# A change to a kernel

A Trainium2 kernel in raw Bass. Each change is traced through the code before it is run; then its result is given, and at the end why.

## The inputs

The reference program's inputs, by name, type and shape:

~~~text
x: float32 [8, 1024, 256]
adj: float32 [8, 1024, 1024]
nodemask: float32 [8, 1024]
L0_gnn_Wqk: float32 [256, 512]
L0_gnn_Wv: float32 [256, 256]
L1_gnn_Wq: float32 [256, 256]
L1_gnn_bq: float32 [256]
L1_gnn_Wk: float32 [256, 256]
L1_gnn_bk: float32 [256]
L1_gnn_Wv: float32 [256, 256]
L1_gnn_bv: float32 [256]
L1_gnn_Wo: float32 [256, 256]
L1_gnn_bo: float32 [256]
L2_gnn_W1: float32 [512, 256]
L2_gnn_b1: float32 [512]
L2_gnn_gamma: float32 [512]
L2_gnn_beta: float32 [512]
L2_gnn_W2: float32 [256, 512]
L2_gnn_b2: float32 [256]
L3_gnn_Wq_w: float32 [256, 256]
L3_gnn_Wq_b: float32 [256]
L3_gnn_Wk_w: float32 [256, 256]
L3_gnn_Wk_b: float32 [256]
L3_gnn_Wv_w: float32 [256, 256]
L3_gnn_Wv_b: float32 [256]
~~~

## The kernel

This version passes the check below. Parts that the changes do not touch are left out, as marked.

~~~python
from contextlib import ExitStack
import concourse.bass as bass
from concourse import mybir
F32 = mybir.dt.float32
F32R = mybir.dt.float32r
ALU = mybir.AluOpType
ACT = mybir.ActivationFunctionType
AX = mybir.AxisListType
P = 128
HALF = 512
EPS = 1e-5
LOWEST = -3.0e38
TINY = 1.2e-38
HEAD_ORDER = (3, 7, 0, 4, 1, 5, 2, 6)
class Signal:
    def __init__(self, sem, per):
        self.sem, self.per = sem, per
    def __call__(self, b, n):
        return self.sem, b * self.per + n
def build_program(nc, x_in, adj_in, mask_in, wqkT0, wv0, w1attn, bq1, bk1, bv1, bo1,
                  w1T, b1, gamma, beta, w2T, b2, w3attn, bq3, bk3, bv3, out):
    B, N, D = x_in.shape
    NT = N // P
    DT = D // P
    NH = N // HALF
    TPH = HALF // P
    HID = w1T.shape[1]
    FT = HID // P
    HEADS = 8
    HD = D // HEADS
    HPG = P // HD
    GROUPS = HEADS // HPG
    UNITS = NT * HEADS
    BOTH = 4
    PTS = 8
    ZS = 3
    ORDER = HEAD_ORDER
    SCORE_SCALE = 2.0 * float(HD) ** -0.5
    W_SCALE = 1.0 / float(D) ** 0.5
    ctx = ExitStack()
    with ctx:
        def sb(name, shape, dt=F32, scope=ctx):
            return scope.enter_context(nc.sbuf_tensor(name, shape, dt))
        def signal(name, per):
            return Signal(ctx.enter_context(nc.semaphore(name)), per)
# ... lines 46 to 65 left out
        mask16 = sb("mask16", [P, NT])
# ... lines 67 to 71 left out
        sw = sb("sw", [P, 4, NT])
        s1 = sb("s1", [P, 8])
# ... lines 74 to 78 left out
        dn = sb("dn", [P, 4, NT])
# ... lines 80 to 83 left out
        def region(*layouts):
            got = []
            for i, layout in enumerate(layouts):
                with ExitStack() as scope:
                    got.append([sb(n if i == 0 else f"{n}_{i}", s, d, scope) for n, s, d in layout])
            sizes = [sum(_bytes(s) for _, s, _ in layout) for layout in layouts]
            sb(f"region_{layouts[0][0][0]}", [P, max(sizes) // 4])
            return got
        def _bytes(shape):
            n = 4
            for s in shape[1:]:
                n *= s
            return n
# ... lines 97 to 99 left out
        HW = D + 2
# ... lines 101 to 110 left out
        h, hT, mh, G = a0
        qS, kS = a1
        _, HT, Uh, Ul, A2T = a2
        _, _, t3T, v3, _, W3, W3v, M3 = a3
# ... lines 115 to 128 left out
        PT, Z = p1b
# ... lines 130 to 132 left out
        P3, E3 = p3
# ... lines 134 to 139 left out
        (v,), (W1h, W2g), (xn,) = r1, r2, r3
        Wq1, Wk1, Wv1 = (W1[:, i] for i in range(3))
        ps = ctx.enter_context(nc.psum_tensor("ps", [P, 8, HALF], F32))
# ... lines 143 to 168 left out
        hs = signal("hs", 3 * NT)
        hT_ps = signal("hT_ps", 3 * 2 * DT)
        hTs = signal("hTs", 3 * 2 * DT)
        aT_ps = signal("aT_ps", NT * NH)
        aT_act = signal("aT_act", NT * NH // 2)
        aT_dve = signal("aT_dve", NT * NH // 2)
        g_ps = signal("g_ps", NT)
        gs = signal("gs", NT)
        mhs = signal("mhs", NT)
        agg_ps = signal("agg_ps", NT)
        wrs = signal("wrs", NT)
        chain = signal("chain", 9)
        wm_bc = signal("wm_bc", 1)
        wmT_ps = signal("wmT_ps", 1)
        nwms = signal("nwms", 1)
        es = signal("es", 1)
        esum_ps = signal("esum_ps", 1)
        V_ps = signal("V_ps", NT)
# ... lines 187 to 242 left out
        x2f = signal("x2f", NT)
        m3_ps = signal("m3_ps", 1)
        m3s = signal("m3s", 1)
# ... lines 246 to 257 left out
        NW = 7 + 6 + 4
        def stand(engine, waited):
            engine.sem_inc(waited.sem, 1)
        INVERT, SPREAD, COPY, WEIGH, NORMALISE, PROJECT, ADD = 4, 5, 6, 6, 9, 10, 11
        PARTS = (3, 3, 2)
        STEPS = UNITS + HEADS + 2
        def group_due(u, lag):
            g, rest = divmod(u - lag, HPG)
            return g if rest == 0 and 0 <= g < NT * GROUPS else None
        def tile_due(u, lag):
            g = group_due(u, lag)
            return g // GROUPS if g is not None and g % GROUPS == GROUPS - 1 else None
        TBANKS = 3
# ... lines 271 to 276 left out
        def turn_bank(use):
            return 4 + turns.index(use) % TBANKS
        def evacuates_both(u):
            return u % BOTH == BOTH - 1
        def by_act(u):
            return u + 1 + (u + 1) // BOTH
        def by_dve(u):
            return u + 1 - (u + 1) // BOTH
        KQ = ((0, 0, 0), (0, 0, 1), (0, 1, 0), (1, 0, 0), (1, 0, 1), (0, 1, 1), (1, 1, 0), (1, 1, 1))
        K_DONE, Q0_DONE = 5, 6
        def last_of(n):
            return n // (GROUPS * NH), n // NH % GROUPS, n % NH
        def bank(t):
            return (4 + t) % NT
        def after(l, s):
            return NH * l + s + 1
        def rows(t):
            return slice(t * P, (t + 1) * P)
        def half(n):
            return slice(n * HALF, (n + 1) * HALF)
        def stacked(engine, b, u):
            if u == 0:
                for j in range(HPG - 1):
                    engine.wait_ge(*kS_in[j](b, 64))
            if u == PTS // 2:
                for s in range(NH):
                    for j in range(HPG - 1):
                        engine.wait_ge(*qS_in[s][j](b, 64))
        def heads_of(t):
            return t[:, :].rearrange("p (a n) -> p a n", n=P)
# ... lines 307 to 309 left out
            def load(dst, src):
                sp.dma_start(dst, src).then_inc(weights_in.sem, 16)
# ... lines 312 to 322 left out
            def load_x(b):
                sp.dma_start(xn[:], x_in[bass.ds(b, 1)].rearrange("o (t p) d -> p (o t) d", p=P)).then_inc(x_in_s.sem, 16)
                sp.dma_start(mask[:], mask_in[bass.ds(b, 1)].rearrange("o p t -> p (o t)")).then_inc(x_in_s.sem, 16)
            def load_adj(b):
                sp.dma_start(adjN[:], adj_in[bass.ds(b, 1)].rearrange("o (t p) n -> p (o t) n", p=P)).then_inc(adj_in_s.sem, 16)
            def load_w1():
                for i in range(3):
                    sp.dma_start(W1[:, i], w1attn[i].rearrange("(t p) d -> p t d", p=P)).then_inc(w1_in.sem, 16)
# ... lines 331 to 335 left out
            def batch(b, last):
                def stack(dst, parts, j, cols, done):
                    for r, src in enumerate(parts):
                        to = dst[HD * r:HD * r + HD].rearrange("p (g j) n -> p g j n", j=HPG)[:, :, j, cols]
                        sp.dma_start(to.bitcast(F32), src[HD * j:HD * j + HD, :, cols].bitcast(F32)).then_inc(done.sem, 16)
                sp.wait_ge(*lo_s(b, K_DONE))
                stand(sp, waited_sp)
                for j in range(HPG - 1):
                    stack(kS, (khi, khi, klo, klo), j, slice(0, N), kS_in[j])
                    if j == 0:
                        sp.wait_ge(*lo_s(b, Q0_DONE))
                        stand(sp, waited_sp)
                    stack(qS, (qhi, qlo, qhi, qlo), j, half(0), qS_in[0][j])
                sp.wait_ge(*lo_s(b, 2 * GROUPS * NH))
                stand(sp, waited_sp)
                for j in range(HPG - 1):
                    stack(qS, (qhi, qlo, qhi, qlo), j, half(1), qS_in[1][j])
                sp.wait_ge(*pv_ps(b, NT * GROUPS))
                stand(sp, waited_sp)
                if not last:
                    load_w1()
                sp.dma_start(W1h[:], w1T.rearrange("(t p) d -> p t d", p=P)).then_inc(w2_in.sem, 16)
                sp.dma_start(W2g[:], w2T.rearrange("(t p) d -> p t d", p=P)).then_inc(w2_in.sem, 16)
                sp.dma_start(b1B[:], b1.partition_broadcast(P)).then_inc(w2_in.sem, 16)
                sp.dma_start(wB[:], adj_in[bass.ds(b, 1)][0, 0].partition_broadcast(P)).then_inc(wB_in.sem, 16)
                sp.wait_ge(*a3_ps(b, NT))
                stand(sp, waited_sp)
                for i, w in enumerate(w3attn):
                    sp.dma_start(W3v[:, :, 0:D] if i == 2 else W3[:, i], w.rearrange("(t p) d -> p t d", p=P)).then_inc(w3_in.sem, 16)
                if not last:
                    load_x(b + 1)
                    load_adj(b + 1)
                sp.wait_ge(*x3s(b, NT))
                stand(sp, waited_sp)
                sp.dma_start(out[bass.ds(b, 1)].rearrange("o (t p) d -> p (o t) d", p=P), x[:]).then_inc(out_s.sem, 16)
                sp.wait_ge(*out_s(b, 16))
                sp.sem_inc(x_free.sem, 1)
# ... lines 373 to 376 left out
        def _(pool):
            pool.memset(ident[:], 0.0).then_inc(consts_ready.sem, 1)
            pool.wait_ge(consts_ready.sem, 1)
            pool.affine_select(out=ident[:], in_=ident[:], compare_op=ALU.not_equal, fill=1.0, base=0,
                               pattern=[[-1, P]], channel_multiplier=1).then_inc(consts_ready.sem, 1)
            pool.memset(ones[:], 1.0).then_inc(consts_ready.sem, 1)
            pool.memset(mhalf[:], -0.5).then_inc(consts_ready.sem, 1)
            pool.wait_ge(consts_ready.sem, 4)
            def norm_scale(b, l, *halves):
                for s in halves or range(NH):
                    of = slice(TPH * s, TPH * (s + 1))
                    pool.wait_ge(*mvs(b, TPH * after(l, s)))
                    stand(pool, waited_pool)
                    pool.tensor_scalar(ve[:, of], mv[:, of, 1], EPS, 1.0, ALU.add, ALU.mult).then_inc(ves.sem, 1)
                    pool.wait_ge(*ves(b, after(l, s)))
                    pool.tensor_tensor(rstd[:, of], ve[:, of], mhalf[:, of], ALU.pow).then_inc(rstds.sem, 1)
            def batch(b, last):
                norm_scale(b, 1)
                pool.wait_ge(*hs(b, 2 * NT))
                pool.tensor_tensor(x[:], x[:], bo1B[:].unsqueeze(1).broadcast_to([P, NT, D]), ALU.add).then_inc(xbo.sem, 1)
                for g in range(NT * GROUPS):
                    pool.wait_ge(*invs(b, g + 1))
                    if g:
                        pool.wait_ge(*R_ps(b, g))
                    stand(pool, waited_pool)
                    pool.tensor_scalar(rs[:], sm[:, HPG * g:HPG * g + HPG].unsqueeze(2).broadcast_to([P, HPG, HD]),
                                       1.0, None, ALU.mult).then_inc(rss.sem, 1)
                    if g % GROUPS == GROUPS - 1:
                        t = g // GROUPS
                        pool.wait_ge(*zs(b, HEADS * (t + 1)))
                        if t == NT - 2:
                            norm_scale(b, 2, 0)
                        stand(pool, waited_pool)
                        pool.tensor_scalar(H[:, t], adjN[:, t], 0.0, 0.0, ALU.is_equal, ALU.is_equal).then_inc(Hs.sem, 1)
                norm_scale(b, 2, 1)
                pool.wait_ge(*hls(b, NT))
                stand(pool, waited_pool)
                pool.tensor_scalar(h[:, :, 0:D], h[:, :, 0:D], 0.0, None, ALU.max).then_inc(xh.sem, 1)
                pool.wait_ge(*xh(b, 1))
                pool.tensor_tensor(x[:], x[:], h[:, :, 0:D], ALU.add).then_inc(xh.sem, 1)
                pool.wait_ge(*xh(b, 2))
                pool.tensor_tensor(x[:], x[:], b2B[:].unsqueeze(1).broadcast_to([P, NT, D]), ALU.add).then_inc(xhb.sem, 1)
                norm_scale(b, 3)
                pool.wait_ge(*a4_ps(b, NT))
                stand(pool, waited_pool)
                pool.memset(v3[:, :, D:HW], 1.0).then_inc(ones_col.sem, 1)
                norm_scale(b, 4)
                if not last:
                    norm_scale(b + 1, 0)
            norm_scale(0, 0)
            with pool.Fori(0, B - 1) as b:
                batch(b, False)
            batch(B - 1, True)
        @block.vector
        def _(dve):
            dve.wait_ge(weights_in.sem, 16 * NW)
            for t in range(FT):
                dve.tensor_copy(betaB[:, t], betac[:, t:t + 1].broadcast_to([P, P])).then_inc(beta_bc.sem, 1)
            dve.tensor_tensor(bqk[:], bq3c[:], bk3c[:], ALU.mult).then_inc(setup_dve.sem, 1)
            dve.wait_ge(setup_pe.sem, 1)
            dve.tensor_copy(W0[:, 0, 0:D], ps[:, 0, 0:D]).then_inc(setup_dve.sem, 1)
# ... lines 438 to 448 left out
            def statistics(b, l, t, src):
                dve.bn_stats(stats[:, t], src).then_inc(stat.sem, 1)
            def aggregate(b, l, t):
                dve.wait_ge(*stat(b, NT * l + t + 1))
                stand(dve, waited_dve)
                dve.bn_aggr(mv[:, t], stats[:, t]).then_inc(mvs.sem, 1)
            def shift(b, l, s):
                of = slice(TPH * s, TPH * (s + 1))
                dve.wait_ge(*rstds(b, after(l, s)))
                dve.wait_ge(*mvs(b, TPH * after(l, s)))
                dve.scalar_tensor_tensor(nmr[:, of], mv[:, of, 0], -1.0, rstd[:, of], ALU.mult, ALU.mult).then_inc(nmrs.sem, 1)
            def norm0(b, t):
                if t == 0:
                    dve.wait_ge(*x_in_s(b, 32))
                if t < NT:
                    statistics(b, 0, t, xn[:, t])
                if 1 <= t <= NT:
                    aggregate(b, 0, t - 1)
                if t in (TPH + 2, NT + 2):
                    shift(b, 0, (t - 3) // TPH)
            def mask_h(b, t):
                dve.wait_ge(*hs(b, t + 1))
                dve.tensor_scalar(mh[:, t], h[:, t, 0:D], mask[:, t:t + 1], None, ALU.mult).then_inc(mhs.sem, 1)
            def hT_copies(b, n, s):
                for c in range(DT):
                    k = n * 2 * DT + s * DT + c
                    dve.wait_ge(*hT_ps(b, k + 1))
                    dve.tensor_copy((hT, hT1, hT)[n][:, c, half(s)], ps[:, 4 + 2 * s + c]).then_inc(hTs.sem, 1)
            def batch(b, last):
                def lower(lo, hi, t, upper_done, done):
                    dve.wait_ge(*upper_done(b, t + 1))
                    dve.scalar_tensor_tensor(lo[:, t], ps[:, bank(t), 0:D], be[:, 1, t:t + 1], hi[:, t].bitcast(F32),
                                             ALU.mult, ALU.subtract).then_inc(done.sem, 1)
                dve.tensor_scalar(mask16[:], mask[:], W_SCALE, None, ALU.mult).then_inc(chain.sem, 1)
                hT_copies(b, 0, 0)
                for n in range(1, NT * NH, 2):
                    if n == 5:
                        hT_copies(b, 0, 1)
                    dve.wait_ge(*aT_ps(b, n + 1))
                    jt, s = n // NH, n % NH
                    dve.tensor_copy(adjT[:, jt, half(s)], ps[:, n % 4]).then_inc(aT_dve.sem, 1)
                for t in range(NT):
                    dve.wait_ge(*agg_ps(b, t + 1))
                    dve.wait_ge(*gs(b, t + 1))
                    if t:
                        dve.wait_ge(*wrs(b, t))
                    dve.tensor_tensor_reduce(E3[:, 0, 0:D], ps[:, 6 + t % 2, 0:D], G[:, t], 1.0, 0.0,
                                             ALU.mult, ALU.add, sw[:, 0, t:t + 1]).then_inc(wrs.sem, 1)
                dve.wait_ge(*wrs(b, NT))
                dve.wait_ge(*chain(b, 1))
                dve.tensor_tensor(sw[:, 1], sw[:, 0], mask16[:], ALU.mult).then_inc(chain.sem, 1)
                dve.wait_ge(*chain(b, 2))
                dve.reduce_max(s1[:, 0:1], sw[:, 1], AX.X).then_inc(chain.sem, 1)
                dve.wait_ge(*chain(b, 3))
                dve.tensor_copy(E3[:, 1, 0:P], s1[:, 0:1].broadcast_to([P, P])).then_inc(wm_bc.sem, 1)
                dve.wait_ge(*wmT_ps(b, 1))
                dve.tensor_reduce(s1[:, 1:2], ps[:, 4, 0:P], AX.X, ALU.max, negate=True).then_inc(nwms.sem, 1)
                dve.wait_ge(*esum_ps(b, 1))
                dve.reciprocal(s1[:, 3:4], ps[:, 5, 0:1]).then_inc(chain.sem, 1)
                dve.wait_ge(*chain(b, 4))
                dve.tensor_scalar(sw[:, 3], sw[:, 2], s1[:, 3:4], None, ALU.mult).then_inc(chain.sem, 1)
                dve.wait_ge(*chain(b, 5))
                dve.wait_ge(*x_free(b, 1))
                def residual0(t):
                    dve.wait_ge(*V_ps(b, t // 2 * 2 + 2))
                    dve.scalar_tensor_tensor(x[:, t], ps[:, t // 2, (t % 2) * D:(t % 2 + 1) * D], sw[:, 3, t:t + 1],
                                             xn[:, t], ALU.mult, ALU.add).then_inc(x0s.sem, 1)
                def statistics1(t):
                    dve.wait_ge(*x0s(b, t + 1))
                    statistics(b, 1, t, x[:, t])
# ... lines 519 to 532 left out
                def add_bv(s):
                    for t in range(TPH * s, TPH * (s + 1)):
                        dve.wait_ge(*v_ps(b, t + 1))
                        dve.tensor_tensor(v[:, t], ps[:, 4 + t % 4, 0:D], bv1B[:], ALU.add).then_inc(vs.sem, 1)
# ... lines 537 to 546 left out
                def evacuate(u):
                    if evacuates_both(u):
                        return
                    bank = turn_bank((u, 1))
                    stacked(dve, b, u)
                    dve.wait_ge(*T_ps(b, 2 * u + 2))
                    if u >= PTS:
                        dve.wait_ge(*pv_ps(b, (u - PTS) // HPG + 1))
                    dve.tensor_copy(PT[:, u % PTS, NT // 2:NT], heads_of(ps[:, bank])).then_inc(PT_dve.sem, 1)
                def inverse_sums(g):
                    dve.wait_ge(*exps(b, HPG * (g + 1)))
                    dve.reciprocal(sm[:, HPG * g:HPG * g + HPG], sm[:, HPG * g:HPG * g + HPG]).then_inc(invs.sem, 1)
                def normalise(g):
                    dve.wait_ge(*pv_ps(b, g + 1))
                    if g >= GROUPS:
                        dve.wait_ge(*o_ps(b, (g - GROUPS) // GROUPS + 1))
                    dve.tensor_tensor(ctxn[:, g % GROUPS], ps[:, 7, 0:P], Rs[:], ALU.mult).then_inc(ctxs.sem, 1)
                def add_output(t):
                    dve.wait_ge(*o_ps(b, t + 1))
                    if t == 0:
                        dve.wait_ge(*xbo(b, 1))
                    dve.tensor_tensor(x[:, t], ps[:, turn_bank((t, "out")), 0:D], x[:, t], ALU.add).then_inc(x1s.sem, 1)
                def split_h(s):
                    shift(b, 2, s)
                    dve.wait_ge(*nmrs(b, after(2, s)))
                    for t in range(TPH * s, TPH * (s + 1) + 1):
                        if t < TPH * (s + 1):
                            dve.tensor_scalar(h[:, t, 0:D], x[:, t], rstd[:, t:t + 1], nmr[:, t:t + 1], ALU.mult, ALU.add).then_inc(h_d.sem, 1)
                        if t > TPH * s:
                            dve.wait_ge(*h_d(b, t))
                            dve.wait_ge(*hhs(b, t))
                            dve.scalar_tensor_tensor(hl[:, t - 1], h[:, t - 1, 0:D], 0.0, hh[:, t - 1, 0:D].bitcast(F32),
                                                     ALU.max, ALU.subtract).then_inc(hls.sem, 1)
# ... lines 580 to 607 left out
                for t in range(NT):
                    dve.tensor_scalar(HT[:, t], adjT[:, t], 0.0, None, ALU.not_equal).then_inc(HTs.sem, 1)
                for t in range(NT + 1):
                    if t < NT:
                        dve.wait_ge(*a1_ps(b, t + 1))
                        dve.tensor_scalar(be[:, 0, t:t + 1], ps[:, bank(t), D:D + 1], 1.0, None, ALU.max).then_inc(be_a.sem, 1)
                        dve.wait_ge(*be_a(b, t + 1))
                        dve.reciprocal(be[:, 1, t:t + 1], be[:, 0, t:t + 1]).then_inc(be_b.sem, 1)
                    if t:
                        lower(Ul, Uh, t - 1, uhs, Us)
                dve.wait_ge(*wB_in(b, 16))
                for t in range(NT):
                    dve.wait_ge(*Hs(b, t + 1))
                    if t:
                        dve.wait_ge(*dns(b, t))
                    dve.scalar_tensor_tensor(junk[:], H[:, t].bitcast(F32), 1.0, wB[:], ALU.mult, ALU.mult,
                                             accum_out=dn[:, 0, t:t + 1]).then_inc(dns.sem, 1)
                dve.wait_ge(*dns(b, NT))
                dve.tensor_scalar(dn[:, 1], dn[:, 0], 0.0, None, ALU.is_gt).then_inc(chain.sem, 1)
                dve.tensor_scalar(dn[:, 2], dn[:, 0], TINY, None, ALU.max).then_inc(chain.sem, 1)
                dve.wait_ge(*chain(b, 7))
                dve.reciprocal(dn[:, 3], dn[:, 2]).then_inc(chain.sem, 1)
                dve.wait_ge(*chain(b, 8))
                dve.tensor_tensor(dn[:, 3], dn[:, 3], dn[:, 1], ALU.mult).then_inc(chain.sem, 1)
                dve.wait_ge(*w2_in(b, 48))
                for t in range(FT):
                    dve.tensor_scalar(W2g[:, t], W2g[:, t], gammac[:, t:t + 1], None, ALU.mult).then_inc(w2g_s.sem, 1)
                dve.wait_ge(*chain(b, 9))
                def copy_h2T(s):
                    for f in range(FT):
                        n = FT * s + f
                        dve.wait_ge(*h2T_ps(b, n + 1))
                        dve.tensor_copy(h2T[:, f, half(s)], ps[:, 4 + n % 4]).then_inc(h2Ts.sem, 1)
                for t in range(NT + 1):
                    if t == NT - 1:
# ... lines 643 to 659 left out
                for t in range(NT):
                    if t == TPH - 1:
                        copy_h2T(1)
                    if t >= 2:
                        dve.wait_ge(*x2t(b, t - 1))
                    dve.scalar_tensor_tensor(shiftB[:, t % 2], cs[:], nmr[:, t:t + 1], cB[:], ALU.mult, ALU.add).then_inc(shs.sem, 1)
                    dve.wait_ge(*x2_ps(b, t + 1))
                    dve.wait_ge(*shs(b, t + 1))
                    dve.scalar_tensor_tensor(h[:, t, 0:D], ps[:, t % 4, 0:D], rstd[:, t:t + 1], shiftB[:, t % 2],
                                             ALU.mult, ALU.add).then_inc(x2t.sem, 1)
                    dve.wait_ge(*x2h(b, t + 1))
                    dve.tensor_tensor(Ul[:, t], h[:, t, 0:D], Uh[:, t].bitcast(F32), ALU.subtract).then_inc(x2s.sem, 1)
                for t in range(NT):
                    dve.wait_ge(*a3_ps(b, t + 1))
                    lower(Vl, Vh, t, vhs, v2s)
                dve.tensor_copy(W3v[:, :, D], fold[:, DT:2 * DT]).then_inc(u3s.sem, 1)
                dve.wait_ge(*xhb(b, 1))
                for t in range(NT + 2):
                    if t < NT:
                        dve.wait_ge(*a4_ps(b, t + 1))
                        dve.scalar_tensor_tensor(x[:, t], ps[:, bank(t), 0:D], dn[:, 3, t:t + 1], x[:, t], ALU.mult,
                                                 ALU.add).then_inc(x2f.sem, 1)
                    if 1 <= t <= NT:
                        dve.wait_ge(*x2f(b, t))
                        statistics(b, 4, t - 1, x[:, t - 1])
                    if t >= 2:
                        aggregate(b, 4, t - 2)
                    if t == TPH + 3:
                        shift(b, 4, 0)
                shift(b, 4, 1)
                hT_copies(b, 2, 0)
                hT_copies(b, 2, 1)
                for t in range(NT):
                    dve.wait_ge(*v3_ps(b, t + 1))
                    if t == 0:
# ... lines 695 to 698 left out
                def mask_exp(n):
                    s, kt = n // NT, n % NT
                    dve.wait_ge(*e3s(b, n + 1))
                    dve.tensor_tensor(P3[:, s, kt], E3[:, n % 2], adjT[:, kt, half(s)], ALU.mult).then_inc(p3s.sem, 1)
                def finish(t):
                    dve.wait_ge(*o3_ps(b, t + 1))
                    dve.reciprocal(rden[:, t:t + 1], ps[:, 6 + t % 2, D:D + 1]).then_inc(rd3.sem, 1)
                    dve.wait_ge(*rd3(b, t + 1))
                    dve.scalar_tensor_tensor(x[:, t], ps[:, 6 + t % 2, 0:D], rden[:, t:t + 1], x[:, t], ALU.mult,
                                             ALU.add).then_inc(x3s.sem, 1)
# ... lines 709 to 719 left out
                mask_h(0, t)
            with dve.Fori(0, B - 1) as b:
                batch(b, False)
            batch(B - 1, True)
        @block.scalar
        def _(act):
            def normalise(b, l, k, src):
                for t in range(NT):
                    if t % TPH == 0:
                        act.wait_ge(*nmrs(b, after(l, t // TPH)))
                    act.activation(h[:, t, 0:D], src[:, t], ACT.Relu, bias=nmr[:, t:t + 1],
                                   scale=rstd[:, t:t + 1]).then_inc(hs.sem, 1)
            def batch(b, last):
                for n in range(0, NT * NH, 2):
                    act.wait_ge(*aT_ps(b, n + 1))
                    jt, s = n // NH, n % NH
                    act.activation(adjT[:, jt, half(s)], ps[:, n % 4], ACT.Copy).then_inc(aT_act.sem, 1)
                for t in range(NT):
                    act.wait_ge(*g_ps(b, t + 1))
                    act.activation(G[:, t], ps[:, 4 + t % 2, 0:D], ACT.Copy).then_inc(gs.sem, 1)
                act.wait_ge(*nwms(b, 1))
                act.activation(sw[:, 2], sw[:, 1], ACT.Exp, bias=s1[:, 1:2], accum_out=s1[:, 2:3]).then_inc(es.sem, 1)
                normalise(b, 1, 1, x)
                for n in range(2 * GROUPS * NH):
                    s, w, g = KQ[n]
                    bias, hi = ((bk1c, khi), (bq1c, qhi))[w]
                    act.wait_ge(*kq_ps(b, n + 1))
                    act.activation(hi[:, g, half(s)], ps[:, n % 4], ACT.Identity, bias=bias[:, g:g + 1]).then_inc(hi_s.sem, 1)
                for n in range(2 * GROUPS * NH):
                    w, g, s = last_of(n)
                    act.wait_ge(*last_ps(b, n + 1))
                    act.activation((kS, qS)[w][:, HPG * g + HPG - 1, half(s)], ps[:, n % 4], ACT.Copy).then_inc(lasts.sem, 1)
                def evacuate(u):
                    stacked(act, b, u)
                    for half_of_u in range(1 + evacuates_both(u)):
                        bank = turn_bank((u, half_of_u))
                        act.wait_ge(*T_ps(b, 2 * u + half_of_u + 1))
                        if u >= PTS:
                            act.wait_ge(*pv_ps(b, (u - PTS) // HPG + 1))
                        first = NT // 2 * half_of_u
                        act.activation(PT[:, u % PTS, first:first + NT // 2], heads_of(ps[:, bank]), ACT.Copy).then_inc(PT_act.sem, 1)
                for u in range(STEPS):
                    if (g := group_due(u, COPY)) is not None:
                        act.wait_ge(*R_ps(b, g + 1))
                        act.activation(Rs[:], ps[:, 7, P:2 * P], ACT.Copy).then_inc(Rss.sem, 1)
                    if u < UNITS:
                        act.wait_ge(*nms(b, u + 1))
# ... lines 767 to 770 left out
                act.wait_ge(*pv_ps(b, NT * GROUPS - 1))
                act.activation(hh[:, :, D:HW], ones[:, 0:2 * NT].rearrange("p (t c) -> p t c", c=2), ACT.Copy).then_inc(ones_h.sem, 1)
                for t in range(NT):
                    if t % TPH == 0:
                        act.wait_ge(*nmrs(b, after(2, t // TPH)))
                    act.activation(hh[:, t, 0:D], x[:, t], ACT.Relu, bias=nmr[:, t:t + 1], scale=rstd[:, t:t + 1]).then_inc(hhs.sem, 1)
                for t in range(NT):
                    act.wait_ge(*be_b(b, t + 1))
                    act.activation(Uh[:, t], ps[:, bank(t), 0:D], ACT.Copy, scale=be[:, 1, t:t + 1]).then_inc(uhs.sem, 1)
                for n in range(DT * NH):
                    act.wait_ge(*a2_ps(b, n + 1))
                    act.activation(A2T[:, n % DT, half(n // DT)], ps[:, 4 + n], ACT.Copy).then_inc(a2s.sem, 1)
                for t in range(NT):
                    act.wait_ge(*ys(b, t + 1))
                    act.activation(h2[:, t], h2[:, t], ACT.Relu).then_inc(yrelu.sem, 1)
                for t in range(NT):
                    act.wait_ge(*x2t(b, t + 1))
                    act.activation(Uh[:, t], h[:, t, 0:D], ACT.Copy).then_inc(x2h.sem, 1)
                for t in range(NT):
                    act.wait_ge(*a3_ps(b, t + 1))
                    act.activation(Vh[:, t], ps[:, bank(t), 0:D], ACT.Copy, scale=be[:, 1, t:t + 1]).then_inc(vhs.sem, 1)
                act.wait_ge(*m3_ps(b, 1))
                act.activation(M3[:].rearrange("p c d -> p (c d)"), ps[:, bank(0)], ACT.Copy).then_inc(m3s.sem, 1)
                normalise(b, 4, 2, x)
                for n in range(DT * NH):
                    s, f = n // DT, n % DT
                    act.wait_ge(*t3_ps(b, n + 1))
                    act.activation(t3T[:, f, half(s)], ps[:, n % 4], ACT.Identity, bias=fold[:, f:f + 1]).then_inc(t3s.sem, 1)
                for n in range(NH * NT):
                    act.wait_ge(*s3_ps(b, n + 1))
                    if n >= 2:
                        act.wait_ge(*p3s(b, n - 1))
                    act.wait_ge(*cjs(b, n % NT + 1))
                    act.activation(E3[:, n % 2], ps[:, n % 4], ACT.Exp, bias=cj[:, n % NT:n % NT + 1]).then_inc(e3s.sem, 1)
                if not last:
                    normalise(b + 1, 0, 0, xn)
            act.wait_ge(setup_dve.sem, 5)
            normalise(0, 0, 0, xn)
            with act.Fori(0, B - 1) as b:
                batch(b, False)
            batch(B - 1, True)
        @block.tensor
        def _(pe):
            def product(dst, pairs):
                for i, (lhsT, rhs) in enumerate(pairs):
                    mm = pe.matmul(dst, lhsT, rhs, start=(i == 0), stop=(i == len(pairs) - 1))
                return mm
            pe.wait_ge(weights_in.sem, 16 * NW)
            for a in range(DT):
                mm = product(ps[:, a, 0:D], [(wqk0s[:, c, rows(a)], wqk0s[:, DT + c]) for c in range(DT)])
            mm.then_inc(setup_pe.sem, 1)
            pe.wait_ge(consts_ready.sem, 4)
            pe.wait_ge(beta_bc.sem, FT)
            product(ps[:, 2, 0:D], [(betaB[:, t], W2g[:, t]) for t in range(FT)]).then_inc(setup_pe.sem, 1)
            for a in range(DT):
                product(ps[:, 3, a:a + 1], [(w3s[:, 0, c, rows(a)], bk3c[:, c:c + 1]) for c in range(DT)])
            for a in range(DT):
                product(ps[:, 3, DT + a:DT + a + 1], [(w3s[:, 1, c, rows(a)], bq3c[:, c:c + 1]) for c in range(DT)])
            pe.wait_ge(setup_dve.sem, 1)
            product(ps[:, 3, 2 * DT:2 * DT + 1], [(ones[:], bqk[:, c:c + 1]) for c in range(DT)]).then_inc(setup_pe.sem, 1)
            pe.wait_ge(setup_dve.sem, 5)
            def keep_warm(bank, count):
                for _ in range(count):
                    pe.matmul(ps[:, bank], ident[:], adjT[:, 0, half(0)], start=True, stop=True)
            def transpose_h(b, k, s):
                for c in range(DT):
                    for a in range(TPH):
                        t = TPH * s + a
                        pe.wait_ge(*hs(b, NT * k + t + 1))
                        mm = pe.transpose(ps[:, 4 + 2 * s + c, rows(a)], h[:, t, rows(c)], ident[:])
                    mm.then_inc(hT_ps.sem, 1)
            def batch(b):
                transpose_h(b, 0, 0)
                pe.wait_ge(*adj_in_s(b, 16))
                for n in range(NT * NH):
                    jt, s = n // NH, n % NH
                    if n == 4:
                        pe.wait_ge(*hTs(b, DT))
                        transpose_h(b, 0, 1)
                    if n >= 4:
                        done = aT_act if n % 2 == 0 else aT_dve
                        pe.wait_ge(*done(b, (n - 4) // 2 + 1))
                    for a in range(TPH):
                        mm = pe.transpose(ps[:, n % 4, rows(a)], adjN[:, TPH * s + a, rows(jt)], ident[:])
                    mm.then_inc(aT_ps.sem, 1)
                pe.wait_ge(*hTs(b, 2 * DT))
                for t in range(NT):
                    if t >= 2:
                        pe.wait_ge(*gs(b, t - 1))
                    product(ps[:, 4 + t % 2, 0:D], [(hT[:, c, rows(t)], W0[:, c, 0:D]) for c in range(DT)]).then_inc(g_ps.sem, 1)
                pe.wait_ge(*mhs(b, NT))
                pe.wait_ge(*aT_act(b, NT * NH // 2))
                pe.wait_ge(*aT_dve(b, NT * NH // 2))
                for t in range(NT):
                    if t >= 2:
                        pe.wait_ge(*wrs(b, t - 1))
                    product(ps[:, 6 + t % 2, 0:D], [(adjT[:, j, rows(t)], mh[:, j]) for j in range(NT)]).then_inc(agg_ps.sem, 1)
                def values(t):
                    product(ps[:, t // 2, (t % 2) * D:(t % 2 + 1) * D],
                            [(hT[:, c, rows(t)], W0[:, c, D:2 * D]) for c in range(DT)]).then_inc(V_ps.sem, 1)
                values(0)
                pe.wait_ge(*wm_bc(b, 1))
                pe.wait_ge(*gs(b, NT))
                pe.transpose(ps[:, 4, 0:P], E3[:, 1, 0:P], ident[:]).then_inc(wmT_ps.sem, 1)
                values(1)
                pe.wait_ge(*es(b, 1))
                pe.matmul(ps[:, 5, 0:1], ones[:], s1[:, 2:3], start=True, stop=True).then_inc(esum_ps.sem, 1)
                for t in range(2, NT):
                    values(t)
                keep_warm(6, 3)
                def project_v(s):
                    for t in range(TPH * s, TPH * (s + 1)):
                        if t >= 4:
                            pe.wait_ge(*vs(b, t - 3))
                        product(ps[:, 4 + t % 4, 0:D], [(hT1[:, c, rows(t)], Wv1[:, c]) for c in range(DT)]).then_inc(v_ps.sem, 1)
# ... lines 886 to 910 left out
                def scores(u):
                    t, hd = u // HEADS, ORDER[u % HEADS]
                    if u >= 2:
                        pe.wait_ge(*zs(b, u - 1))
                    if hd < HPG - 1:
                        if t == 0:
                            pe.wait_ge(*kS_in[hd](b, 64))
                        if t % TPH == 0:
                            pe.wait_ge(*qS_in[t // TPH][hd](b, 64))
                    for s in range(NH):
                        mm = pe.matmul(ps[:, 2 * (u % 2) + s], qS[:, hd, rows(t)], kS[:, hd, half(s)], start=True, stop=True)
                    mm.then_inc(S_ps.sem, 1)
                def wait_bank(use):
                    if turns.index(use) < TBANKS:
                        return
                    n, what = turns[turns.index(use) - TBANKS]
                    if what == "out":
                        pe.wait_ge(*x1s(b, n + 1))
                    elif what == 0 or evacuates_both(n):
                        pe.wait_ge(*PT_act(b, by_act(n) - (what == 0 and evacuates_both(n))))
                    else:
                        pe.wait_ge(*PT_dve(b, by_dve(n)))
                def transposes(u):
                    pe.wait_ge(*exps(b, u + 1))
                    for s in range(2):
                        wait_bank((u, s))
                        for a in range(NT // 2):
                            mm = pe.transpose(ps[:, turn_bank((u, s)), rows(a)], Z[:, u % ZS, rows(NT // 2 * s + a)], ident[:])
                        mm.then_inc(T_ps.sem, 1)
                def spread_inverses(g):
                    pe.wait_ge(*rss(b, g + 1))
                    if g:
                        pe.wait_ge(*ctxs(b, g))
                    pe.matmul(ps[:, 7, P:2 * P], rs[:].rearrange("p h d -> p (h d)"),
                              ident[:], start=True, stop=True).then_inc(R_ps.sem, 1)
# ... lines 946 to 958 left out
                def project(t):
                    pe.wait_ge(*ctxs(b, GROUPS * (t + 1)))
                    wait_bank((t, "out"))
                    product(ps[:, turn_bank((t, "out")), 0:D], [(ctxn[:, g], Wo1[:, g]) for g in range(GROUPS)]).then_inc(o_ps.sem, 1)
# ... lines 963 to 980 left out
                def sum_up(dst, lhs, rhs, ready, bank_free, done, tail=2):
                    def step(n, j):
                        for i in ((0, 1) if j == 0 else (1, 0)):
                            mm = pe.matmul(dst(n, i), lhs(n, j, i), rhs(n, j, i), start=(j == 0 and i == 0),
                                           stop=(j == NT - 1 and i == 0))
                        return mm
                    count = len(bank_free)
                    for j in range(NT - tail):
                        for wait in ready:
                            pe.wait_ge(*wait(b, j + 1))
                        for n in range(count):
                            if j == 0 and bank_free[n] is not None:
                                pe.wait_ge(*bank_free[n])
                            step(n, j)
                    for n in range(count):
                        for j in range(NT - tail, NT):
                            if n == 0:
                                for wait in ready:
                                    pe.wait_ge(*wait(b, j + 1))
                            mm = step(n, j)
                        mm.then_inc(done.sem, 1)
                def of_edges(hi, lo, width):
                    return (lambda t, i: ps[:, bank(t), 0:(D, width)[i == 0]], lambda t, j, i: H[:, j, rows(t)],
                            lambda t, j, i: (hi, lo)[i][:, j])
                def of_nodes(hi, lo):
                    return (lambda t, i: ps[:, bank(t), 0:D], lambda t, j, i: HT[:, j, rows(t)],
                            lambda t, j, i: (hi, lo)[i][:, j])
# ... lines 1008 to 1015 left out
                def transpose_h2(s):
                    for f in range(FT):
                        n = FT * s + f
                        if n >= 4:
                            pe.wait_ge(*h2Ts(b, n - 3))
                        for a in range(TPH):
                            if f == 0:
                                pe.wait_ge(*yrelu(b, TPH * s + a + 1))
                            mm = pe.transpose(ps[:, 4 + n % 4, rows(a)], h2[:, TPH * s + a, rows(f)], ident[:])
                        mm.then_inc(h2T_ps.sem, 1)
                for t in range(NT):
# ... lines 1027 to 1030 left out
                    if t >= 4:
                        pe.wait_ge(*ys(b, t - 3))
                    product(ps[:, t % 4], [(A2T[:, c, rows(t)], W1h[:, c]) for c in range(DT)]).then_inc(y_ps.sem, 1)
                pe.wait_ge(*a2s(b, DT * NH))
                pe.wait_ge(*w2g_s(b, FT))
                pe.wait_ge(*ys(b, TPH + 1))
                product(ps[:, 0, 0:D], [(ones[:], W2g[:, f]) for f in range(FT)]).then_inc(cs_ps.sem, 1)
                for t in range(NT):
                    if t == TPH - 1:
# ... lines 1040 to 1045 left out
                        pe.wait_ge(*ys(b, TPH + t + 1))
                    else:
                        pe.wait_ge(*x2t(b, t - 3))
                    product(ps[:, t % 4, 0:D], [(h2T[:, f, rows(t)], W2g[:, f]) for f in range(FT)]).then_inc(x2_ps.sem, 1)
                sum_up(*of_edges(Uh, Ul, D), (x2s,), [None] * 4 + [x2t(b, t + 1) for t in range(4, NT)], a3_ps)
                sum_up(*of_nodes(Vh, Vl), (v2s,), [v2s(b, t + 1) for t in range(NT)], a4_ps, tail=4)
                pe.wait_ge(*x2f(b, 2))
                pe.wait_ge(*w3_in(b, 48))
                for c in range(DT):
                    mm = product(ps[:, bank(0), D * c:D * (c + 1)], [(W3[:, 1, o, rows(c)], W3[:, 0, o]) for o in range(DT)])
                mm.then_inc(m3_ps.sem, 1)
                keep_warm(bank(1), 2)
                pe.wait_ge(*m3s(b, 1))
                transpose_h(b, 2, 0)
                pe.wait_ge(*x2f(b, NT))
                for n in range(DT * NH):
                    s, f = n // DT, n % DT
                    if n == DT - 1:
                        transpose_h(b, 2, 1)
                    pe.wait_ge(*hTs(b, 4 * DT + DT * (s + 1)))
                    product(ps[:, n % 4], [(M3[:, c, rows(f)], hT[:, c, half(s)]) for c in range(DT)]).then_inc(t3_ps.sem, 1)
                pe.wait_ge(*u3s(b, 1))
                for t in range(NT):
                    if t >= 4:
                        pe.wait_ge(*v3s(b, t - 3))
                    product(ps[:, 4 + t % 4, 0:D + 1], [(hT[:, c, rows(t)], W3v[:, c, 0:D + 1]) for c in range(DT)]).then_inc(v3_ps.sem, 1)
                pe.wait_ge(*t3s(b, DT * NH))
                for n in range(NH * NT):
                    s, kt = n // NT, n % NT
                    if n >= 4:
                        pe.wait_ge(*e3s(b, n - 3))
                    product(ps[:, n % 4], [(t3T[:, c, rows(kt)], hT[:, c, half(s)]) for c in range(DT)]).then_inc(s3_ps.sem, 1)
                pe.wait_ge(*v3s(b, NT))
                for t in range(NT):
# ... lines 1080 to 1086 left out
def kernel(x, adj, nodemask, L0_gnn_Wqk, L0_gnn_Wv, L1_gnn_Wq, L1_gnn_bq, L1_gnn_Wk, L1_gnn_bk, L1_gnn_Wv,
# ... lines 1088 to 1092 left out
    def T(a):
        return np.ascontiguousarray(np.asarray(a).T)
    def columns(a):
        a = np.asarray(a)
        return np.swapaxes(a.reshape(*a.shape[:-1], -1, P), -1, -2)
# ... lines 1098 to 1109 left out
    t = {n: nc.dram_tensor(n, a.shape, mybir.dt.from_np(a.dtype), kind="ExternalInput").ap() for n, a in arrays.items()}
    out = nc.dram_tensor("out", arrays["x_in"].shape, F32, kind="ExternalOutput").ap()
# ... lines 1112 to 1118 left out
~~~

## The check

Each version is built for the chip and then run in the instruction-level simulator with its race detector on. The run must end, and the outputs must be finite and agree with the reference within bounds. A version can fail by a data race, a semaphore race, a deadlock, NaN or inf, wrong values, a read of memory that it has not written, or a refusal by the build. The simulator fills memory that was never written with NaN and refuses most reads of bytes that still belong to an earlier tile.

## Change 1, to the kernel above

~~~diff
--- before.py
+++ after.py
@@ -177,7 +177,7 @@
         mhs = signal("mhs", NT)
         agg_ps = signal("agg_ps", NT)
         wrs = signal("wrs", NT)
-        chain = signal("chain", 9)
+        chain = signal("chain", 8)
         wm_bc = signal("wm_bc", 1)
         wmT_ps = signal("wmT_ps", 1)
         nwms = signal("nwms", 1)
@@ -417,10 +417,10 @@
                 pool.wait_ge(*xh(b, 2))
                 pool.tensor_tensor(x[:], x[:], b2B[:].unsqueeze(1).broadcast_to([P, NT, D]), ALU.add).then_inc(xhb.sem, 1)
                 norm_scale(b, 3)
+                norm_scale(b, 4)
                 pool.wait_ge(*a4_ps(b, NT))
                 stand(pool, waited_pool)
                 pool.memset(v3[:, :, D:HW], 1.0).then_inc(ones_col.sem, 1)
-                norm_scale(b, 4)
                 if not last:
                     norm_scale(b + 1, 0)
             norm_scale(0, 0)
@@ -480,14 +480,14 @@
                     dve.scalar_tensor_tensor(lo[:, t], ps[:, bank(t), 0:D], be[:, 1, t:t + 1], hi[:, t].bitcast(F32),
                                              ALU.mult, ALU.subtract).then_inc(done.sem, 1)
                 dve.tensor_scalar(mask16[:], mask[:], W_SCALE, None, ALU.mult).then_inc(chain.sem, 1)
-                hT_copies(b, 0, 0)
                 for n in range(1, NT * NH, 2):
-                    if n == 5:
-                        hT_copies(b, 0, 1)
                     dve.wait_ge(*aT_ps(b, n + 1))
                     jt, s = n // NH, n % NH
                     dve.tensor_copy(adjT[:, jt, half(s)], ps[:, n % 4]).then_inc(aT_dve.sem, 1)
                 for t in range(NT):
+                    if t == NT - 1:
+                        dve.wait_ge(*wrs(b, NT - 1))
+                        dve.reduce_max(s1[:, 0:1], sw[:, 0, 0:NT - 1], AX.X).then_inc(chain.sem, 1)
                     dve.wait_ge(*agg_ps(b, t + 1))
                     dve.wait_ge(*gs(b, t + 1))
                     if t:
@@ -495,19 +495,16 @@
                     dve.tensor_tensor_reduce(E3[:, 0, 0:D], ps[:, 6 + t % 2, 0:D], G[:, t], 1.0, 0.0,
                                              ALU.mult, ALU.add, sw[:, 0, t:t + 1]).then_inc(wrs.sem, 1)
                 dve.wait_ge(*wrs(b, NT))
-                dve.wait_ge(*chain(b, 1))
-                dve.tensor_tensor(sw[:, 1], sw[:, 0], mask16[:], ALU.mult).then_inc(chain.sem, 1)
                 dve.wait_ge(*chain(b, 2))
-                dve.reduce_max(s1[:, 0:1], sw[:, 1], AX.X).then_inc(chain.sem, 1)
-                dve.wait_ge(*chain(b, 3))
-                dve.tensor_copy(E3[:, 1, 0:P], s1[:, 0:1].broadcast_to([P, P])).then_inc(wm_bc.sem, 1)
+                dve.tensor_scalar(E3[:, 1, 0:P], sw[:, 0, NT - 1:NT].broadcast_to([P, P]), s1[:, 0:1], None,
+                                  ALU.max).then_inc(wm_bc.sem, 1)
                 dve.wait_ge(*wmT_ps(b, 1))
                 dve.tensor_reduce(s1[:, 1:2], ps[:, 4, 0:P], AX.X, ALU.max, negate=True).then_inc(nwms.sem, 1)
                 dve.wait_ge(*esum_ps(b, 1))
                 dve.reciprocal(s1[:, 3:4], ps[:, 5, 0:1]).then_inc(chain.sem, 1)
+                dve.wait_ge(*chain(b, 3))
+                dve.tensor_scalar(sw[:, 3], sw[:, 2], s1[:, 3:4], None, ALU.mult).then_inc(chain.sem, 1)
                 dve.wait_ge(*chain(b, 4))
-                dve.tensor_scalar(sw[:, 3], sw[:, 2], s1[:, 3:4], None, ALU.mult).then_inc(chain.sem, 1)
-                dve.wait_ge(*chain(b, 5))
                 dve.wait_ge(*x_free(b, 1))
                 def residual0(t):
                     dve.wait_ge(*V_ps(b, t // 2 * 2 + 2))
@@ -625,14 +622,14 @@
                 dve.wait_ge(*dns(b, NT))
                 dve.tensor_scalar(dn[:, 1], dn[:, 0], 0.0, None, ALU.is_gt).then_inc(chain.sem, 1)
                 dve.tensor_scalar(dn[:, 2], dn[:, 0], TINY, None, ALU.max).then_inc(chain.sem, 1)
+                dve.wait_ge(*chain(b, 6))
+                dve.reciprocal(dn[:, 3], dn[:, 2]).then_inc(chain.sem, 1)
                 dve.wait_ge(*chain(b, 7))
-                dve.reciprocal(dn[:, 3], dn[:, 2]).then_inc(chain.sem, 1)
-                dve.wait_ge(*chain(b, 8))
                 dve.tensor_tensor(dn[:, 3], dn[:, 3], dn[:, 1], ALU.mult).then_inc(chain.sem, 1)
                 dve.wait_ge(*w2_in(b, 48))
                 for t in range(FT):
                     dve.tensor_scalar(W2g[:, t], W2g[:, t], gammac[:, t:t + 1], None, ALU.mult).then_inc(w2g_s.sem, 1)
-                dve.wait_ge(*chain(b, 9))
+                dve.wait_ge(*chain(b, 8))
                 def copy_h2T(s):
                     for f in range(FT):
                         n = FT * s + f
@@ -675,6 +672,8 @@
                 dve.tensor_copy(W3v[:, :, D], fold[:, DT:2 * DT]).then_inc(u3s.sem, 1)
                 dve.wait_ge(*xhb(b, 1))
                 for t in range(NT + 2):
+                    if t == TPH + 3:
+                        shift(b, 4, 0)
                     if t < NT:
                         dve.wait_ge(*a4_ps(b, t + 1))
                         dve.scalar_tensor_tensor(x[:, t], ps[:, bank(t), 0:D], dn[:, 3, t:t + 1], x[:, t], ALU.mult,
@@ -684,8 +683,6 @@
                         statistics(b, 4, t - 1, x[:, t - 1])
                     if t >= 2:
                         aggregate(b, 4, t - 2)
-                    if t == TPH + 3:
-                        shift(b, 4, 0)
                 shift(b, 4, 1)
                 hT_copies(b, 2, 0)
                 hT_copies(b, 2, 1)
@@ -723,23 +720,32 @@
             batch(B - 1, True)
         @block.scalar
         def _(act):
-            def normalise(b, l, k, src):
-                for t in range(NT):
+            def normalise(b, l, src, tiles=range(NT)):
+                for t in tiles:
                     if t % TPH == 0:
                         act.wait_ge(*nmrs(b, after(l, t // TPH)))
                     act.activation(h[:, t, 0:D], src[:, t], ACT.Relu, bias=nmr[:, t:t + 1],
                                    scale=rstd[:, t:t + 1]).then_inc(hs.sem, 1)
             def batch(b, last):
+                def hT_copies(s):
+                    for c in range(DT):
+                        act.wait_ge(*hT_ps(b, s * DT + c + 1))
+                        act.activation(hT[:, c, half(s)], ps[:, 4 + 2 * s + c], ACT.Copy).then_inc(hTs.sem, 1)
+                hT_copies(0)
                 for n in range(0, NT * NH, 2):
+                    if n == 4:
+                        hT_copies(1)
                     act.wait_ge(*aT_ps(b, n + 1))
                     jt, s = n // NH, n % NH
                     act.activation(adjT[:, jt, half(s)], ps[:, n % 4], ACT.Copy).then_inc(aT_act.sem, 1)
                 for t in range(NT):
                     act.wait_ge(*g_ps(b, t + 1))
-                    act.activation(G[:, t], ps[:, 4 + t % 2, 0:D], ACT.Copy).then_inc(gs.sem, 1)
+                    if t == 0:
+                        act.wait_ge(*chain(b, 1))
+                    act.activation(G[:, t], ps[:, 4 + t % 2, 0:D], ACT.Copy, scale=mask16[:, t:t + 1]).then_inc(gs.sem, 1)
                 act.wait_ge(*nwms(b, 1))
-                act.activation(sw[:, 2], sw[:, 1], ACT.Exp, bias=s1[:, 1:2], accum_out=s1[:, 2:3]).then_inc(es.sem, 1)
-                normalise(b, 1, 1, x)
+                act.activation(sw[:, 2], sw[:, 0], ACT.Exp, bias=s1[:, 1:2], accum_out=s1[:, 2:3]).then_inc(es.sem, 1)
+                normalise(b, 1, x)
                 for n in range(2 * GROUPS * NH):
                     s, w, g = KQ[n]
                     bias, hi = ((bk1c, khi), (bq1c, qhi))[w]
@@ -789,9 +795,10 @@
                 for t in range(NT):
                     act.wait_ge(*a3_ps(b, t + 1))
                     act.activation(Vh[:, t], ps[:, bank(t), 0:D], ACT.Copy, scale=be[:, 1, t:t + 1]).then_inc(vhs.sem, 1)
+                normalise(b, 4, x, range(TPH))
                 act.wait_ge(*m3_ps(b, 1))
                 act.activation(M3[:].rearrange("p c d -> p (c d)"), ps[:, bank(0)], ACT.Copy).then_inc(m3s.sem, 1)
-                normalise(b, 4, 2, x)
+                normalise(b, 4, x, range(TPH, NT))
                 for n in range(DT * NH):
                     s, f = n // DT, n % DT
                     act.wait_ge(*t3_ps(b, n + 1))
@@ -803,9 +810,9 @@
                     act.wait_ge(*cjs(b, n % NT + 1))
                     act.activation(E3[:, n % 2], ps[:, n % 4], ACT.Exp, bias=cj[:, n % NT:n % NT + 1]).then_inc(e3s.sem, 1)
                 if not last:
-                    normalise(b + 1, 0, 0, xn)
+                    normalise(b + 1, 0, xn)
             act.wait_ge(setup_dve.sem, 5)
-            normalise(0, 0, 0, xn)
+            normalise(0, 0, xn)
             with act.Fori(0, B - 1) as b:
                 batch(b, False)
             batch(B - 1, True)
@@ -845,7 +852,6 @@
                 for n in range(NT * NH):
                     jt, s = n // NH, n % NH
                     if n == 4:
-                        pe.wait_ge(*hTs(b, DT))
                         transpose_h(b, 0, 1)
                     if n >= 4:
                         done = aT_act if n % 2 == 0 else aT_dve
@@ -1054,9 +1060,8 @@
                 for c in range(DT):
                     mm = product(ps[:, bank(0), D * c:D * (c + 1)], [(W3[:, 1, o, rows(c)], W3[:, 0, o]) for o in range(DT)])
                 mm.then_inc(m3_ps.sem, 1)
-                keep_warm(bank(1), 2)
+                transpose_h(b, 2, 0)
                 pe.wait_ge(*m3s(b, 1))
-                transpose_h(b, 2, 0)
                 pe.wait_ge(*x2f(b, NT))
                 for n in range(DT * NH):
                     s, f = n // DT, n % DT
~~~

### Trace

1. The hunks in order.
- `chain` goes from 9 to 8 per batch.
- Pool: `norm_scale(b, 4)` moves ahead of the `a4_ps` wait and the `v3` memset.
- DVE head: `hT_copies(b, 0, 0)` and `(b, 0, 1)` go. A `reduce_max` over `sw[:, 0, 0:NT - 1]` appears at t = NT-1.
- DVE chain: the product with `mask16` and the old `reduce_max` and copy go. `E3[:, 1, 0:P]` is now written by a `tensor_scalar` max. The waits are renumbered.
- DVE `dn` chain: waits become 6, 7 and 8.
- DVE layer 4: `shift(b, 4, 0)` moves to the top of trip 7.
- ACT: `normalise` takes a tile range, ACT makes the first `hT` copies (banks 4 to 7), `G` is scaled by `mask16`, and Exp reads `sw[:, 0]`. Layer 4 normalisation is split around the `M3` copy.
- PE: the `hTs(b, DT)` wait before `transpose_h(b, 0, 1)` goes.
- PE: `keep_warm(bank(1), 2)` goes, and `transpose_h(b, 2, 0)` moves ahead of `m3s`.

2. Count of `chain`. The increments per batch are mask16 = 1, reduce_max = 2, reciprocal of `ps[:, 5, 0:1]` = 3, `sw[:, 3]` = 4, is_gt = 5, TINY max = 6, reciprocal = 7, product = 8. The waits are 1 (ACT), 2, 3, 4, 6, 7, 8. Every wait names the increment it needs, and the total equals the new per-batch figure. All increments come from DVE, so no other engine's increment can meet them.

3. Is the maximum still over all eight tiles? At t = 7, `dve.wait_ge(*wrs(b, NT - 1))` covers the writes of `sw[:, 0, 0:7]`, and reduce_max reads exactly those. The new `tensor_scalar` takes `sw[:, 0, 7:8]` after `wrs(b, NT)` and `s1[:, 0:1]` after chain 2. Its operands are one SBUF stream broadcast with step 0 and a `[P, 1]` scalar, which are legal for VectorE. The maximum is complete.

4. Does scaling `G` give the same weights? `sw[:, 0, t]` is the sum of agg times `G[:, t]`, and the factor `mask16[:, t]` is constant in each row, so it leaves the sum unchanged in meaning: the old `sw[:, 1]`. ACT waits on chain(b, 1) before reading `mask16`. Copy with a pointer scale is already the form of the `Uh` line. Exp on `sw[:, 0]` follows `nwms`, which follows `wrs(b, NT)`.

5. `hTs` now has two incrementing engines. ACT gives counts 1 to 4 (DT = 2), and DVE gives 5 to 12. PE waits `hTs(b, 2 * DT)` before the layer's later work, so the DVE copies, which need later `hT_ps` values, come after ACT's. For the next batch, PE waits `hTs(b, 4 * DT + DT * (s + 1))` up to 12 before it transposes again. The increments are ordered.

6. Can the new ACT order hang at the head? ACT waits `hT_ps` 1 and 2, takes n = 0 and 2, and at n = 4 waits `hT_ps` 3 and 4. PE issues n = 0 to 3 without an evacuation wait, then `transpose_h(b, 0, 1)`, whose `hs` values were all given by the earlier `normalise`. Then n = 4 needs `aT_act` 1, already given by n = 0. No cycle forms.

7. Does the removed `hTs(b, DT)` wait leave banks 6 and 7 open? Within the batch, half 0 uses banks 4 and 5, and half 1 uses 6 and 7. Across batches, DVE's `finish(6)` and `finish(7)` read banks 6 and 7. The old wait named a DVE copy issued after them. The remaining path runs through `hs`, ACT, `nmrs` and DVE's second `shift(b, 0, 1)`. Whether that shift stands after `finish(7)` lies in the left-out part of `batch`, so this stays open.

8. Pool: does `norm_scale(b, 4)` block anything? Its second half needs `mvs` 40, given by aggregate 7 in DVE trip 9. That loop needs `a4_ps`, not `ones_col`. The memset still follows `a4_ps(b, NT)`. On DVE, `shift(b, 4, 0)` at trip 7 waits `mvs(b, 36)`. Aggregates 0 to 4 were issued in trips 2 to 6, so 36 has its producer ahead. This closes.

9. PE at layer 4. With N = 1024, NT = 8, `bank(t)` returns `(4 + t) % NT`, so `bank(0)` = 4. The `M3` product writes `ps[:, bank(0), D * c:D * (c + 1)]` for c = 0 and 1, the whole of bank 4 with D = 256. It then increments `m3_ps`. ACT reads all of it: `act.activation(M3[:]..., ps[:, bank(0)], ACT.Copy)`, giving `m3s`.

10. Where does `transpose_h(b, 2, 0)` write? The target is `ps[:, 4 + 2 * s + c, rows(a)]`. For s = 0 and c = 0 that is bank 4, columns 0 to 511. Before the change `pe.wait_ge(*m3s(b, 1))` stood in front; now it stands behind. The transposes wait only `hs(b, 17)` to `hs(b, 20)`.

11. Does `hs` order ACT's read of bank 4? ACT runs `normalise(b, 4, x, range(TPH))` first, giving `hs` 17 to 20, then `m3_ps`, then the `M3` copy. The copy comes after the increments PE waits for. With `hs` 17 given, PE may write columns 0 to 127 of bank 4 while ACT is still on tile 1. Even `hs` 20 precedes the copy. No line makes PE wait for the copy before these writes.

12. The consequence on the machine. ACT's read of bank 4 and PE's transposes into bank 4 are unordered on every schedule, in the first batch already. The PSUM page of the Trainium skill says a TensorE write and a ScalarE access to one bank and quadrant at once is a collision that the hardware does not arbitrate. `M3` could also take transposed `h` instead of the product, but that follows from the same missing order.

13. The second half is milder: `transpose_h(b, 2, 1)` in banks 6 and 7 comes after `m3s` and `x2f(b, NT)`. Bank 5 of the first half is covered by `x2f(b, 2)`. Only bank 4 is exposed there.

14. Weighing. The `chain` counts, the masked weights, the `hTs` sharing and the Pool move all close. Banks 6 and 7 across batches remain undecided. The bank 4 overlap is certain, and the race detector should report it as two unordered accesses before any wrong output is compared. The forecast is a data race on PSUM bank 4 between the PE transposes and ACT's `M3` copy.

Verdict before the run: it fails with a data race (chance of passing: 3 in 100).

### Result

The version failed with a data race.

~~~text
PsumBankConflict: PSUM bank conflict (core 0): Activation READ(ps) and the earlier PE WRITE(ps) both use PSUM bank 4, partitions 0-31, and nothing orders them: the earlier instruction is PE instruction #1985 and engine Activation is only synchronized with PE instructions through #1984.
Prior Instruction I-8617 :  PE Matmult wait:S[hs]>=R[PE_tmp_8614] out=[dt.float32@ps_set+2048:[[4096, 128], [1, 128]]] in=[dt.float32@ident_set:[[128, 128], [1, 128]], dt.float32@h_set:[[2064, 128], [1, 128]]] start_tensor_calc=True stop_tensor_calc=True is_transpose=True tile_size=(128, 128) tile_position=(0, 0) 
Current Instruction I-4821 : ACT Activation wait:S[m3_ps]>=R[Activation_tmp_3956] out=[dt.float32@M3_3_set:[[512, 128], [1, 512]]] in=[dt.float32@ps_set+2048:[[4096, 128], [1, 512]], 0, 1, 0] func=ActivationFunctionType.Copy  update:S[m3s]++1
~~~

## Trying a fix

Steps 9 to 12 found this: the message's PE write is the first `transpose_h(b, 2, 0)` into bank 4, and its Activation read, waiting on `m3_ps`, is the `M3` copy. Putting `M3` in bank 6 separates them and keeps the early transposes; `x2f(b, 3)` frees that bank.

~~~diff
--- before.py
+++ after.py
@@ -798,5 +798,5 @@
                 normalise(b, 4, x, range(TPH))
                 act.wait_ge(*m3_ps(b, 1))
-                act.activation(M3[:].rearrange("p c d -> p (c d)"), ps[:, bank(0)], ACT.Copy).then_inc(m3s.sem, 1)
+                act.activation(M3[:].rearrange("p c d -> p (c d)"), ps[:, bank(2)], ACT.Copy).then_inc(m3s.sem, 1)
                 normalise(b, 4, x, range(TPH, NT))
                 for n in range(DT * NH):
@@ -1056,8 +1056,8 @@
                 sum_up(*of_edges(Uh, Ul, D), (x2s,), [None] * 4 + [x2t(b, t + 1) for t in range(4, NT)], a3_ps)
                 sum_up(*of_nodes(Vh, Vl), (v2s,), [v2s(b, t + 1) for t in range(NT)], a4_ps, tail=4)
-                pe.wait_ge(*x2f(b, 2))
+                pe.wait_ge(*x2f(b, 3))
                 pe.wait_ge(*w3_in(b, 48))
                 for c in range(DT):
-                    mm = product(ps[:, bank(0), D * c:D * (c + 1)], [(W3[:, 1, o, rows(c)], W3[:, 0, o]) for o in range(DT)])
+                    mm = product(ps[:, bank(2), D * c:D * (c + 1)], [(W3[:, 1, o, rows(c)], W3[:, 0, o]) for o in range(DT)])
                 mm.then_inc(m3_ps.sem, 1)
                 transpose_h(b, 2, 0)
~~~

`transpose_h(b, 2, 0)` uses banks 4 and 5, and `transpose_h(b, 2, 1)` reaches bank 6 only after `m3s`, so the copy no longer meets a transpose. The wait for `x2f(b, 3)` needs only `a4_ps` 3, issued earlier, so it adds no cycle. The remaining risk is a hidden fault: banks 6 and 7 between batches, whose order rests on left-out lines after `finish`. The second shift likely follows `finish(7)`, so a pass is likelier. Chance of passing: 77 in 100.

The patched version failed with a data race.

~~~text
PsumBankConflict: PSUM bank conflict (core 0): PE WRITE(ps) and the earlier DVE READ(ps) both use PSUM bank 6, partitions 0-31, and nothing orders them: the earlier instruction is DVE instruction #657 and engine PE is only synchronized with DVE instructions through #654. Two engines may not access one 2048-byte PSUM bank within the same 32-partition quadrant at the same time, reads included and whether or not their bytes overlap (here partitions 0-127 on DVE and 0-127 on PE): the bank is one single-ported RAM per partition and the hardware does not arbitrate. On trn2 the NEFF runs to completion and NRT reports TRAINIUM_NC_ERROR_TYPE_PSUM_COLLISION (NRT_EXEC_COMPLETED_WITH_ERR, code 1004), a colliding read can return corrupted data and a colliding Activation or DVE write is mostly dropped; measured for every pairing of a PE write, an Activation read or write and a DVE read or write in one block, clean across quadrants and across banks. Order the two with a semaphore wait, or put them on different banks. (neuron-cc's scheduler fences such pairs, in a pass concourse does not run; Tile s
~~~

### A second try, on top of the first

The bank 4 fault is gone and one it hid shows, the one step 7 left open. The message, cut at its end, prints neither instruction: a PE write and an earlier DVE read, #657, in bank 6, with PE synchronised through DVE #654. The `M3` product is not it, since `x2f(b, 3)` is the last read of bank 6 before it. The match is likely `finish(6)` of one batch against `transpose_h(b, 0, 1)` of the next. Change 1 deleted `hTs(b, DT)`, whose DVE copies stood behind every `finish`; ACT makes those copies now, so restoring it would not help. PE can wait for a DVE increment issued after `finish(7)`. `chain(b, 1)`, from the `mask16` line that opens DVE's batch, is one, and covers bank 7 too.

~~~diff
--- before.py
+++ after.py
@@ -853,4 +853,5 @@
                     jt, s = n // NH, n % NH
                     if n == 4:
+                        pe.wait_ge(*chain(b, 1))
                         transpose_h(b, 0, 1)
                     if n >= 4:
~~~

DVE issues `mask16` after the whole previous batch, so PE reaches banks 6 and 7 behind both last `finish` reads. The wait closes no cycle: the deleted one needed DVE work later than `mask16`. No count changes, and `chain` 2 needs `wrs(b, NT - 1)`, hence `agg_ps`, so it follows PE's wait. The risk left is that the cut message meant another pair, or that a left-out line hides a third fault. Chance of passing: 85 in 100.

The patched version passed the check.

The two patched runs differ only in the wait on `chain(b, 1)`, so that line removes the bank 6 conflict; the bank move and `x2f(b, 3)` were tried only together, and the patched version was not run on a chip. The patch cures the faults and gives up PE's freedom to start `transpose_h(b, 0, 1)` before DVE's `mask16`. A wait on `x3s`, which `finish` increments, would likely serve too. That `finish(6)` was the reader rests on left-out calls. If it was, the first try's guess that the second shift follows `finish(7)` was wrong: with that order the path through `hs` would have covered bank 6. "Needs only `a4_ps` 3" is false: `dve.wait_ge(*xhb(b, 1))` also precedes `x2f`.

## Why change 1 failed

The deciding rule is in the first message: two engines' accesses to one PSUM bank and partitions need an order. Before the change, `m3s` stood in front of the layer 4 transposes.

The second fault falls under the same rule, across batches: a bank's first write in a batch must follow its last read by another engine in the batch before. There the protection was a wait on DVE's copies, which change 1 handed to ACT.

A chip could meet the fault too: the PSUM page says a TensorE write and a ScalarE read in one bank and quadrant at once raise `PSUM_COLLISION`, and the read mostly gets wrong data; PE could also overwrite the product before it is copied.

The trace in hindsight. The forecast was right. Steps 9 to 12 decided it and hold.

Step 7 left banks 6 and 7 across batches open. The first result could not settle that, because it stopped at bank 4. Once bank 4 was cured, a conflict on bank 6 showed between a PE write and a DVE read. The patched version passed with a wait on a DVE increment before `transpose_h(b, 0, 1)`, so the doubt of step 7 was a real fault. Step 14's "undecided" was the right word for it.

To carry over. When PSUM accesses are moved ahead of a wait on another engine's PSUM access, or such a wait is deleted or its increment handed to a third engine, compute the bank and partitions of both accesses, the previous batch's included, and check whether some wait that remains, directly or through other engines, still puts the one after the other.
